# A change to a kernel

A Trainium2 kernel in Tile for eight cores. Each change is traced through the code before it is run; then its result is given, and at the end why.

## The inputs

From the reference program:

~~~python
kernel_name = 'mk_seq_postln_d1_jaxref_r8_f17f9a'
~~~

The reference program's inputs, by name, type and shape, before any split over the cores:

~~~text
L0_attn_x: bfloat16 [1, 1024, 512]
L0_attn_wq: bfloat16 [512, 4096]
L0_attn_wk: bfloat16 [512, 1024]
L0_attn_wv: bfloat16 [512, 1024]
L0_attn_wo: bfloat16 [4096, 512]
L0_ffn_ln_w: bfloat16 [512]
L0_ffn_gate_w: bfloat16 [1792, 512]
L0_ffn_up_w: bfloat16 [1792, 512]
L0_ffn_down_w: bfloat16 [512, 1792]
~~~

## The kernel

This version passes the check below.

~~~python
import numpy as np
import ml_dtypes
import concourse.bass as bass
from concourse import mybir
BF = mybir.dt.bfloat16
F32 = mybir.dt.float32
ALU = mybir.AluOpType
ACTF = mybir.ActivationFunctionType
ET = mybir.EngineType
T, HID, HD, NH = 1024, 512, 128, 4
GROUPS = [list(range(8))]
IT = 112
RMS_EPS = 1e-5
LN_EPS = 1e-5
SCALE = float(1.0 / np.sqrt(HD))
T0 = (5, 0)
NT = (3, 5)
M = (48, 80)
def input_shard_spec():
    c = ("core_a", "core_b", "hbm")
    return {
        "L0_attn_wq": (None, c),
        "L0_attn_wk": (None, c),
        "L0_attn_wv": (None, c),
        "L0_attn_wo": (c, None),
        "L0_ffn_gate_w": (c, None),
        "L0_ffn_up_w": (c, None),
        "L0_ffn_down_w": (None, c),
    }
def _rope_tables():
    THETA, FACTOR, HI_FF, LO_FF, ORIG_MAX = (500000.0, 8.0, 4.0, 1.0, 1024)
    inv = 1.0 / THETA ** (np.arange(0, HD, 2, dtype=np.float64) / HD)
    wavelen = 2.0 * np.pi / inv
    low_wl = ORIG_MAX / LO_FF
    high_wl = ORIG_MAX / HI_FF
    smooth = (ORIG_MAX / wavelen - LO_FF) / (HI_FF - LO_FF)
    scaled = np.where(wavelen > low_wl, inv / FACTOR, inv)
    mid = (wavelen <= low_wl) & (wavelen >= high_wl)
    scaled = np.where(mid, (1 - smooth) * inv / FACTOR + smooth * inv, scaled)
    inv = scaled.astype(np.float32)
    pos = np.arange(T, dtype=np.float32)
    fr = pos[:, None] * inv[None, :]
    emb = np.concatenate([fr, fr], axis=-1)
    return np.cos(emb).T.copy(), np.sin(emb).T.copy()
def _sel():
    sel = np.zeros((128, 5, 80), np.float32)
    for p in range(128):
        for t in range(5):
            sel[p, t, 16 * t + p % 16] = 1.0
    return sel.reshape(128, 400).astype(ml_dtypes.bfloat16)
def kernel(tc, ins, outs):
    nc = tc.nc
    out = outs[0]
    x = ins["L0_attn_x"]
    cos_np, sin_np = _rope_tables()
    sin_np[64:128] *= -1.0
    tab = nc.inline_tensor(
        np.concatenate([cos_np, sin_np], axis=1).astype(ml_dtypes.bfloat16), name="ropetab"
    )
    cst = nc.inline_tensor(_sel(), name="constmats")
    with (
        tc.sbuf_pool(name="w", bufs=1) as wp,
        tc.sbuf_pool(name="pt", bufs=4) as pp,
        tc.sbuf_pool(name="tmp", bufs=2) as tp,
        tc.psum_pool(name="ps_s", bufs=2) as ps_s,
        tc.psum_pool(name="ps_o", bufs=2) as ps_o,
        tc.psum_pool(name="ps_m", bufs=2) as ps_m,
    ):
        warm = wp.tile([128, 512], BF, name="warm")
        nc.vector.memset(warm[:], 0.0)
        warm2 = wp.tile([128, 1], BF, name="warm2")
        ident_t = wp.tile([128, 128], BF, name="ident")
        ident = ident_t[:]
        mask_t = wp.tile([128, 128], BF, name="mask")
        mask = mask_t[:]
        sel = wp.tile([128, 5, 80], BF, name="sel")
        x_sb = wp.tile([128, 8, HID], BF, name="x_sb")
        wq = wp.tile([128, 4, 512], BF, name="wq")
        wk = wp.tile([128, 4, 128], BF, name="wk")
        wv = wp.tile([128, 4, 128], BF, name="wv")
        wo = wp.tile([128, 4, 512], BF, name="wo")
        tabs = wp.tile([128, 2, T], BF, name="tabs")
        gw = wp.tile([IT, 2, HID], BF, name="gw")
        uw = wp.tile([IT, 2, HID], BF, name="uw")
        dw = wp.tile([128, 4, 2 * IT], BF, name="dw")
        lnw = wp.tile([128, 4], BF, name="lnw")
        xres = [wp.tile([M[c], HID], BF, name=f"xres{c}") for c in range(2)]
        nc.gpsimd.memset(ident, 1.0)
        nc.gpsimd.affine_select(
            ident, ident, pattern=[[1, 128]], compare_op=ALU.is_equal, fill=0.0, base=0, channel_multiplier=-1
        )
        nc.gpsimd.memset(mask, 1.0)
        nc.gpsimd.affine_select(
            mask, mask, pattern=[[1, 128]], compare_op=ALU.is_ge, fill=0.0, base=0, channel_multiplier=-1
        )
        slab = wp.tile([128, 2816], BF, name="slab")
        wall = wp.tile([128, 8, 2816], BF, name="wall")
        pieces = (((0, 1), (2,)), ((0, 1, 2, 3, 4),))
        send = [[wp.tile([128, len(p), HID], BF, name=f"send{c}{i}") for i, p in enumerate(pieces[c])] for c in (0, 1)]
        recv = [[wp.tile([128, len(p), HID], BF, name=f"recv{c}{i}") for i, p in enumerate(pieces[c])] for c in (0, 1)]
        res = [wp.tile([M[c], HID], BF, name=f"res{c}") for c in range(2)]
        gat = [wp.tile([M[c], 8, HID], BF, name=f"gat{c}") for c in range(2)]
        mhalf = wp.tile([80, 1], F32, name="mhalf")
        nc.gpsimd.memset(mhalf[:], -0.5)
        v1 = wp.tile([128, 8, 129], BF, name="v1")
        nc.gpsimd.memset(v1[:, :, 128:129], 1.0)
        nc.gpsimd.memset(slab[64:128, 1792:2816], 0.0)
        xT = wp.tile([128, 4, T], BF, name="xT")
        kq = wp.tile([128, 1 + NH, T], BF, name="kq")
        aT = [wp.tile([128, NH, 128 * NT[c]], BF, name=f"aT{c}") for c in range(2)]
        with (
            tc.collective(
                replica_groups=GROUPS,
                shared_outs=[wall[:], gat[0][:], gat[1][:]] + [r[:] for rc in recv for r in rc],
                sems=6,
            ) as cc,
            tc.manual_schedule(engines={ET.PE, ET.SP, ET.Pool}),
        ):
            xv = x[0].rearrange("(t p) h -> p t h", p=128)
            tabv = tab[:, :].rearrange("p (c t) -> p c t", c=2)
            def load_x(eng, t, n=1):
                eng.dma_start(out=x_sb[:, t : t + n, :], in_=xv[:, t : t + n, :])
            load_x(nc.sync, 0)
            load_x(nc.scalar, 1)
            load_x(nc.sync, 2)
            load_x(nc.scalar, 3)
            nc.sync.dma_start(out=wk[:], in_=ins["L0_attn_wk"].rearrange("(p k) n -> p k n", p=128))
            nc.scalar.dma_start(out=wq[:], in_=ins["L0_attn_wq"].rearrange("(p k) n -> p k n", p=128))
            nc.sync.dma_start(out=tabs[:, :, 0:512], in_=tabv[:, :, 0:512])
            load_x(nc.sync, 4, 2)
            load_x(nc.sync, 6, 2)
            nc.sync.dma_start(out=wv[:], in_=ins["L0_attn_wv"].rearrange("(p k) n -> p k n", p=128))
            nc.sync.dma_start(out=tabs[:, :, 512:1024], in_=tabv[:, :, 512:1024])
            def load_gu():
                nc.sync.dma_start(out=lnw[:], in_=ins["L0_ffn_ln_w"].rearrange("(k p) -> p k", p=128))
                nc.sync.dma_start(out=gw[:], in_=ins["L0_ffn_gate_w"].rearrange("(k p) n -> p k n", p=IT))
                nc.sync.dma_start(out=uw[:], in_=ins["L0_ffn_up_w"].rearrange("(k p) n -> p k n", p=IT))
            def load_dw():
                nc.sync.dma_start(out=dw[:], in_=ins["L0_ffn_down_w"].rearrange("(k p) n -> p k n", p=128))
            def load_rest():
                nc.sync.dma_start(out=wo[:], in_=ins["L0_attn_wo"].rearrange("(k p) n -> p k n", p=128))
                nc.sync.dma_start(out=sel[:], in_=cst[:, :].rearrange("p (t m) -> p t m", t=5))
                pid = nc.sync.partition_id()
                xr = x[0].rearrange("(m r) h -> m r h", r=8)
                for c in (1, 0):
                    nc.sync.dma_start(
                        out=xres[c][:],
                        in_=xr[16 * T0[c] : 16 * T0[c] + M[c], bass.ds(pid, 1), :].rearrange("m r h -> m (r h)"),
                    )
            nc.scalar.activation(warm2[:], warm[:, 0:1], ACTF.Exp)
            pw = ps_m.tile([128, 512], F32, name="psm")
            for _ in range(7):
                nc.tensor.matmul(pw[:], warm[:, 0:128], warm[:], start=True, stop=True)
            st = {}
            def xtr(t):
                pool, name = ((ps_s, "pss"), (ps_m, "psm"), (ps_s, "pss"), (ps_o, "pso"))[t // 2]
                pt = pool.tile([128, 4, 128], BF, name=name)
                for k in range(4):
                    nc.tensor.transpose(pt[:, k, :], x_sb[:, t, k : HID : 4], ident)
                if t in (0, 2):
                    nc.vector.tensor_copy(xT[:, :, bass.ts(t, 128)], pt[:])
                else:
                    nc.scalar.copy(xT[:, :, bass.ts(t, 128)], pt[:])
            def proj_rope(i, half, dma=True):
                if dma:
                    ps = ps_s.tile([128, 2, 512], F32, name="pss")
                    pb = [ps[:, b, :] for b in range(2)]
                else:
                    pool, name = ((ps_o, "pso"), (ps_m, "psm"))[i // 2]
                    pb = []
                    for b in range(2):
                        p1 = pool.tile([128, 512], F32, name=name)
                        pb.append(p1[:])
                for b in range(2):
                    ii, hf = (i + b, half) if half is not None else (i, b)
                    for k in range(4):
                        w = wk[:, k, :] if ii == 0 else wq[:, k, 128 * ii - 128 : 128 * ii]
                        nc.tensor.matmul(pb[b], w, xT[:, k, bass.ts(hf, 512)], start=k == 0, stop=k == 3)
                if half is not None:
                    dst = kq[:, i : i + 2, bass.ts(half, 512)]
                    cos, sin = (
                        tabs[:, a, bass.ts(half, 512)].unsqueeze(1).to_broadcast([128, 2, 512]) for a in range(2)
                    )
                else:
                    dst = kq[:, i, :].rearrange("p (b t) -> p b t", b=2)
                    cos, sin = (tabs[:, a, :].rearrange("p (b t) -> p b t", b=2) for a in range(2))
                raw = tp.tile([128, 2, 512], BF, name="raw")
                t1 = tp.tile([128, 2, 512], BF, name="t1")
                t2 = tp.tile([128, 2, 512], BF, name="t2")
                st["t2"] = t2
                if dma:
                    nc.scalar.copy(raw[:], ps[:])
                    u = tp.tile([128, 2, 512], BF, name="u")
                    nc.vector.tensor_mul(u[:], raw[:], sin)
                    nc.sync.dma_start(out=t2[0:64], in_=u[64:128])
                    nc.sync.dma_start(out=t2[64:128], in_=u[0:64])
                    nc.gpsimd.tensor_mul(t1[:], raw[:], cos)
                    nc.vector.tensor_add(dst, t1[:], t2[:])
                else:
                    for b in range(2):
                        nc.scalar.copy(raw[:, b], pb[b])
                        nc.vector.tensor_mul(t2[0:64, b], raw[64:128, b], sin[64:128, b])
                        nc.vector.tensor_mul(t2[64:128, b], raw[0:64, b], sin[0:64, b])
                        nc.vector.tensor_mul(t1[:, b], raw[:, b], cos[:, b])
                        nc.vector.tensor_add(dst[:, b], t1[:, b], t2[:, b])
            def vproj(g):
                pv = ps_m.tile([128, 4, 128], F32, name="psm")
                for t in range(4):
                    for k in range(4):
                        nc.tensor.matmul(
                            pv[:, t, :], xT[:, k, bass.ts(4 * g + t, 128)], wv[:, k, :], start=k == 0, stop=k == 3
                        )
                nc.scalar.copy(v1[:, 4 * g : 4 * g + 4, 0:128], pv[:])
            def slab_gu(wi, wt):
                pt = ps_m.tile([128, 4, 2, IT], BF, name="psm")
                for k in range(4):
                    for i in range(2):
                        nc.tensor.transpose(pt[:, k, i, :], wt[:, i, bass.ts(k, 128)], ident[0:IT, 0:IT])
                nc.vector.tensor_copy(
                    slab[:, 896 * wi : 896 * wi + 896], pt[:].rearrange("p k a b -> p (k a b)")
                )
            def slab_d():
                pt = ps_m.tile([IT, 2, 512], BF, name="psm")
                for i in range(2):
                    for k in range(4):
                        nc.tensor.transpose(pt[:, i, bass.ts(k, 128)], dw[:, k, bass.ts(i, IT)], ident)
                nc.vector.tensor_copy(slab[0:IT, 1792:2816], pt[:].rearrange("p a b -> p (a b)"))
            def gather_w():
                nc.gpsimd.tensor_copy(warm2[:], st["t2"][:, 0, 0:1])
                inc = cc.remote_dma_broadcast_einops(
                    wall[:], slab[:], remote_sem=cc.sems[0], repeat="R p c -> S p R c"
                )
                cc.wait_inc(cc.sems[0], inc, acquire=[wall[:]])
            PLAN = {
                1: (
                    ([(0, 0, 0, 0, 4), (1, 0, 1, 1, 3)], (0, 4, 2)),
                    (
                        [(0, 0, 2, 2, 2), (0, 2, 3, 3, 1), (0, 3, 0, 4, 1)]
                        + [(1, 0, 4, 4, 1), (1, 1, 1, 4, 1), (1, 2, 2, 4, 1), (1, 3, 3, 4, 1)],
                        (0, 2, 3),
                    ),
                ),
                0: (
                    ([(0, 0, 0, 5, 3), (1, 0, 1, 5, 3)], None),
                    ([(0, 0, 2, 5, 3), (1, 0, 3, 5, 3)], None),
                    ([(0, 0, 4, 5, 3), (1, 0, 5, 5, 3)], (3, 1, 1)),
                    ([(0, 0, 6, 6, 2), (0, 2, 7, 7, 1)], (0, 2, 2)),
                ),
            }
            def s_group(c, h, g):
                if g == 0:
                    st[c, h] = dict(P=pp.tile([128, 2816], BF, name="P"), at={}, tot=0)
                d = st[c, h]
                blocks, diag = PLAN[c][g]
                ps = ps_s.tile([128, 2, 512], F32, name="pss")
                n0 = sum(b[4] for b in blocks if b[0] == 0)
                n1 = sum(b[4] for b in blocks if b[0] == 1)
                for bank, o, j, t, n in blocks:
                    nc.tensor.matmul(
                        ps[:, bank, 128 * o : 128 * (o + n)], kq[:, 0, bass.ts(j, 128)],
                        kq[:, 1 + h, 128 * t : 128 * (t + n)], start=True, stop=True,
                    )
                    for i in range(n):
                        d["at"][j, t + i] = d["tot"] + 128 * (n0 * bank + o + i)
                dst = d["P"][:, d["tot"] : d["tot"] + 128 * (n0 + n1)]
                if n0 == n1:
                    dst, src = dst.rearrange("p (b q) -> p b q", b=2), ps[:, :, 0 : 128 * n0]
                else:
                    src = ps[:].rearrange("p a b -> p (a b)")[:, 0 : 128 * (n0 + n1)]
                nc.scalar.activation(dst, src, ACTF.Exp, scale=SCALE)
                if diag:
                    o, step, n = diag
                    o = d["tot"] + 128 * o
                    blk = d["P"][:, o : o + 128 * step * n].rearrange("p (b q) -> p b q", b=n)[:, :, 0:128]
                    nc.vector.tensor_mul(blk, blk, mask.unsqueeze(1).to_broadcast([128, n, 128]))
                d["tot"] += 128 * (n0 + n1)
            def av(c, h, ts):
                d = st[c, h]
                if "an" not in d:
                    d["an"] = pp.tile([128, 5, 128], BF, name="an")
                n, t0 = len(ts), ts[0]
                po = ps_o.tile([128, 3, 129], F32, name="pso")
                for i, ti in enumerate(ts):
                    t = T0[c] + ti
                    for j in range(t + 1):
                        o = d["at"][j, t]
                        nc.tensor.matmul(po[:, i, :], d["P"][:, o : o + 128], v1[:, j, :], start=j == 0, stop=j == t)
                rl = tp.tile([128, 3], F32, name="rl")
                nc.vector.reciprocal(rl[:, 0:n], po[:, 0:n, 128])
                nc.vector.tensor_mul(
                    d["an"][:, t0 : t0 + n, :], po[:, 0:n, 0:128], rl[:, 0:n].unsqueeze(2).to_broadcast([128, n, 128])
                )
            def tr(c, h, ts):
                pt = ps_m.tile([128, 5, 128], BF, name="psm")
                n = len(ts)
                for i, t in enumerate(ts):
                    nc.tensor.transpose(pt[:, i, :], st[c, h]["an"][:, t, :], ident)
                nc.vector.tensor_copy(
                    aT[c][:, h, 128 * ts[0] : 128 * (ts[0] + n)], pt[:, 0:n, :].rearrange("p a b -> p (a b)")
                )
            def oproj(c, t):
                po = ps_m.tile([128, 512], F32, name="psm")
                for h in range(NH):
                    nc.tensor.matmul(
                        po[:], aT[c][:, h, bass.ts(t, 128)], wo[:, h, :], start=h == 0, stop=h == NH - 1
                    )
                i = [t in p for p in pieces[c]].index(True)
                dst = send[c][i][:, t - pieces[c][i][0], :]
                if c == 0 and t == 2:
                    nc.vector.tensor_copy(dst[:, 0:256], po[:, 0:256])
                    nc.scalar.copy(dst[:, 256:512], po[:, 256:512])
                elif t % 2 == 0:
                    nc.vector.tensor_copy(dst, po[:])
                else:
                    nc.scalar.copy(dst, po[:])
                if t == pieces[c][i][-1]:
                    sem = cc.sems[1 + (2 if c == 1 else i)]
                    inc = cc.remote_dma_broadcast_einops(
                        recv[c][i][:].rearrange("p t h -> p (t h)"),
                        send[c][i][:].rearrange("p t h -> p (t h)"),
                        remote_sem=sem,
                        rearrange="R (a S) c -> S (R a) c",
                    )
                    cc.wait_inc(sem, inc, acquire=[recv[c][i][:]])
            def ln(halves, m, dsts):
                s6 = tp.tile([80, 2, 6], F32, name="s6")
                for i in range(2):
                    nc.vector.bn_stats(s6[0:m, i], halves[i])
                mv = tp.tile([80, 2], F32, name="mv")
                nc.vector.bn_aggr(mv[0:m], s6[0:m])
                for dst, rms in dsts:
                    vv = tp.tile([80, 1], F32, name=f"vv{rms}")
                    if rms:
                        nc.vector.tensor_scalar(
                            vv[0:m], mv[0:m, 1:2], 1.0 + RMS_EPS, LN_EPS * RMS_EPS, op0=ALU.mult, op1=ALU.add
                        )
                    else:
                        nc.vector.tensor_scalar_add(vv[0:m], mv[0:m, 1:2], LN_EPS)
                    rs = tp.tile([80, 1], F32, name=f"rs{rms}")
                    nc.gpsimd.tensor_tensor(rs[0:m], vv[0:m], mhalf[0:m], op=ALU.pow)
                    nb = tp.tile([80, 1], F32, name=f"nb{rms}")
                    nc.vector.scalar_tensor_tensor(
                        nb[0:m], rs[0:m], -1.0, mv[0:m, 0:1], op0=ALU.mult, op1=ALU.mult
                    )
                    nc.scalar.activation(
                        dst[:, 256:512], halves[1], ACTF.Identity, scale=rs[0:m], bias=nb[0:m]
                    )
                    nc.vector.tensor_scalar(
                        dst[:, 0:256], halves[0], mv[0:m, 0:1], rs[0:m], op0=ALU.subtract, op1=ALU.mult
                    )
            fs = [{}, {}]
            def ysum(c):
                m = M[c]
                pool, name = ((ps_o, "pso"), (ps_m, "psm"))[c]
                halves = []
                for i in range(2):
                    py_t = pool.tile([128, 256], F32, name=name)
                    halves.append(py_t[0:m, :])
                for i in range(2):
                    py, cs = halves[i], bass.ts(i, 256)
                    nc.tensor.matmul(py, ident[0:m, 0:m], xres[c][:, cs], start=True, stop=False)
                    for k, p in enumerate(pieces[c]):
                        for b, t in enumerate(p):
                            nc.tensor.matmul(
                                py, sel[:, t, 0:m], recv[c][k][:, b, cs], start=False, stop=t == NT[c] - 1
                            )
                nx = tp.tile([80, HID], BF, name="nx")
                z = tp.tile([80, HID], BF, name="z")
                ln(halves, m, [(nx[0:m], 1), (z[0:m], 0)])
                fs[c].update(nx=nx, z=z)
            def nxtr(c):
                m = M[c]
                pool, name = ((ps_s, "pss"), (ps_m, "psm"))[c]
                pt = pool.tile([128, 4, 128], BF, name=name)
                for k in range(4):
                    nc.tensor.transpose(pt[:, k, 0:m], fs[c]["nx"][0:m, bass.ts(k, 128)], ident[0:m, 0:m])
                nxT = tp.tile([128, 4, 80], BF, name="nxT")
                nc.vector.tensor_mul(
                    nxT[:, :, 0:m], pt[:, :, 0:m], lnw[:].unsqueeze(2).to_broadcast([128, 4, m])
                )
                fs[c]["nxT"] = nxT
                fs[c]["hT"] = tp.tile([128, 16, 80], BF, name="hT")
            def gateup(c, q):
                m = M[c]
                nxT, hT = fs[c]["nxT"], fs[c]["hT"]
                if c == 1:
                    pg_t = ps_s.tile([128, 2, 512], F32, name="pss")
                    pg = pg_t[:, :, 0 : 4 * m]
                else:
                    pool, name = ((ps_s, "pss"), (ps_o, "pso"))[q // 2]
                    pg_t = pool.tile([128, 2, 192], F32, name=name)
                    pg = pg_t[:]
                for i in range(4):
                    r, ii = (4 * q + i) // 2, i % 2
                    for w in range(2):
                        for k in range(4):
                            o = 896 * w + k * 224 + ii * IT
                            nc.tensor.matmul(
                                pg[:, w, i * m : i * m + m], wall[:, r, o : o + 128], nxT[:, k, 0:m],
                                start=k == 0, stop=k == 3,
                            )
                g, u = pg[0:IT, 0, :], pg[0:IT, 1, :]
                th = tp.tile([IT, 320], F32, name="th")
                nc.scalar.activation(th[:, 0 : 4 * m], g, ACTF.Tanh, scale=0.5)
                nc.vector.scalar_tensor_tensor(
                    th[:, 0 : 4 * m], th[:, 0 : 4 * m], 1.0, g, op0=ALU.add, op1=ALU.mult
                )
                nc.vector.scalar_tensor_tensor(
                    hT[0:IT, 4 * q : 4 * q + 4, 0:m],
                    th[:, 0 : 4 * m].rearrange("p (a b) -> p a b", a=4),
                    0.5,
                    u.rearrange("p (a b) -> p a b", a=4),
                    op0=ALU.mult, op1=ALU.mult,
                )
            def down(c, q):
                m = M[c]
                if q == 0:
                    fs[c]["pd"] = ps_m.tile([128, 4, 128], F32, name="psm")
                pd = fs[c]["pd"]
                for i in range(4 * q, 4 * q + 4):
                    for hc in range(4):
                        o = 1792 + 512 * (i % 2) + 128 * hc
                        nc.tensor.matmul(
                            pd[:, hc, 0:m], wall[0:IT, i // 2, o : o + 128], fs[c]["hT"][0:IT, i, 0:m],
                            start=i == 0 and hc == 0, stop=i == 15 and hc == 3, skip_group_check=True,
                        )
                if q == 3:
                    yT = tp.tile([128, 4, 80], BF, name="yT")
                    nc.vector.tensor_copy(yT[:, :, 0:m], pd[:, :, 0:m])
                    fs[c]["yT"] = yT
            def back(c):
                m = M[c]
                pool, name = ((ps_o, "pso"), (ps_m, "psm"))[c]
                halves = []
                for i in range(2):
                    pf_t = pool.tile([128, 256], F32, name=name)
                    pf = pf_t[0:m, :]
                    halves.append(pf)
                    nc.tensor.matmul(
                        pf, ident[0:m, 0:m], fs[c]["z"][0:m, bass.ts(i, 256)], start=True, stop=False,
                        skip_group_check=True,
                    )
                    for b in range(2):
                        nc.tensor.matmul(
                            pf[:, bass.ts(b, 128)], fs[c]["yT"][:, 2 * i + b, 0:m], ident, start=False, stop=b == 1,
                            skip_group_check=True,
                        )
                ln(halves, m, [(res[c][:], 0)])
                inc = cc.remote_dma_broadcast_einops(
                    gat[c][:], res[c][:], remote_sem=cc.sems[4 + c], repeat="R p c -> S p R c"
                )
                cc.wait_inc(cc.sems[4 + c], inc, acquire=[gat[c][:]])
                ov = out[0].rearrange("(m r) h -> m r h", r=8)
                nc.sync.dma_start(out=ov[16 * T0[c] : 16 * T0[c] + m], in_=gat[c][:])
            for t in range(4):
                xtr(t)
            proj_rope(0, 0, dma=False)
            proj_rope(2, 0, dma=False)
            load_gu()
            load_dw()
            for t in range(4, 8):
                xtr(t)
            vproj(0)
            slab_gu(0, gw)
            slab_gu(1, uw)
            s_group(1, 0, 0)
            load_rest()
            proj_rope(4, None)
            slab_d()
            s_group(1, 1, 0)
            proj_rope(0, 1)
            s_group(1, 2, 0)
            proj_rope(2, 1)
            vproj(1)
            gather_w()
            s_group(1, 3, 0)
            av(1, 0, (0, 1))
            av(1, 1, (0, 1))
            s_group(1, 0, 1)
            av(1, 2, (0, 1))
            s_group(1, 1, 1)
            av(1, 0, (2, 3, 4))
            av(1, 3, (0, 1))
            s_group(1, 2, 1)
            av(1, 1, (2, 3, 4))
            tr(1, 0, range(5))
            s_group(1, 3, 1)
            av(1, 2, (2, 3, 4))
            tr(1, 1, range(5))
            s_group(0, 0, 0)
            av(1, 3, (2, 3, 4))
            tr(1, 2, range(5))
            s_group(0, 0, 1)
            s_group(0, 0, 2)
            tr(1, 3, range(5))
            oproj(1, 0)
            s_group(0, 0, 3)
            oproj(1, 1)
            for h in range(NH):
                for g in range(4):
                    if h < NH - 1:
                        s_group(0, h + 1, g)
                    if h == 0 and g < 3:
                        oproj(1, g + 2)
                    if g == 1 and h > 0:
                        tr(0, h - 1, range(3))
                    if h == 2 and g == 2:
                        ysum(1)
                    if g == 1:
                        av(0, h, (0, 1))
                    if g == 3:
                        av(0, h, (2,))
            tr(0, 3, (0, 1))
            nxtr(1)
            oproj(0, 0)
            oproj(0, 1)
            tr(0, 3, (2,))
            oproj(0, 2)
            for q in range(3):
                gateup(1, q)
            ysum(0)
            gateup(1, 3)
            for q in range(4):
                down(1, q)
            nxtr(0)
            gateup(0, 0)
            gateup(0, 1)
            back(1)
            gateup(0, 2)
            gateup(0, 3)
            for q in range(4):
                down(0, q)
            back(0)
~~~

## The check

Each version is built for the chip and then run in the instruction-level simulator with its race detector on. The run must end, and the outputs must be finite and agree with the reference within bounds. A version can fail by a data race, a semaphore race, a deadlock, NaN or inf, wrong values, a read of memory that it has not written, or a refusal by the build. The simulator fills memory that was never written with NaN and refuses most reads of bytes that still belong to an earlier tile. Tile gives a tile its slot at its first write; tiles of one tag take their slots in the order in which the code first writes them, while other ready work may be reordered; a deadlock over slots is found when the kernel is built.

## Change 1, to the kernel above

~~~diff
--- before.py
+++ after.py
@@ -102,6 +102,7 @@
         gat = [wp.tile([M[c], 8, HID], BF, name=f"gat{c}") for c in range(2)]
         mhalf = wp.tile([80, 1], F32, name="mhalf")
         nc.gpsimd.memset(mhalf[:], -0.5)
+        lnwc = wp.tile([128, 4], F32, name="lnwc")
         v1 = wp.tile([128, 8, 129], BF, name="v1")
         nc.gpsimd.memset(v1[:, :, 128:129], 1.0)
         nc.gpsimd.memset(slab[64:128, 1792:2816], 0.0)
@@ -114,7 +115,7 @@
                 shared_outs=[wall[:], gat[0][:], gat[1][:]] + [r[:] for rc in recv for r in rc],
                 sems=6,
             ) as cc,
-            tc.manual_schedule(engines={ET.PE, ET.SP, ET.Pool}),
+            tc.manual_schedule(engines={ET.PE, ET.SP}),
         ):
             xv = x[0].rearrange("(t p) h -> p t h", p=128)
             tabv = tab[:, :].rearrange("p (c t) -> p c t", c=2)
@@ -133,6 +134,7 @@
             nc.sync.dma_start(out=tabs[:, :, 512:1024], in_=tabv[:, :, 512:1024])
             def load_gu():
                 nc.sync.dma_start(out=lnw[:], in_=ins["L0_ffn_ln_w"].rearrange("(k p) -> p k", p=128))
+                nc.gpsimd.tensor_scalar_mul(lnwc[:], lnw[:], float((1.0 + RMS_EPS) ** -0.5))
                 nc.sync.dma_start(out=gw[:], in_=ins["L0_ffn_gate_w"].rearrange("(k p) n -> p k n", p=IT))
                 nc.sync.dma_start(out=uw[:], in_=ins["L0_ffn_up_w"].rearrange("(k p) n -> p k n", p=IT))
             def load_dw():
@@ -149,7 +151,7 @@
                     )
             nc.scalar.activation(warm2[:], warm[:, 0:1], ACTF.Exp)
             pw = ps_m.tile([128, 512], F32, name="psm")
-            for _ in range(7):
+            for _ in range(6):
                 nc.tensor.matmul(pw[:], warm[:, 0:128], warm[:], start=True, stop=True)
             st = {}
             def xtr(t):
@@ -161,48 +163,23 @@
                     nc.vector.tensor_copy(xT[:, :, bass.ts(t, 128)], pt[:])
                 else:
                     nc.scalar.copy(xT[:, :, bass.ts(t, 128)], pt[:])
-            def proj_rope(i, half, dma=True):
-                if dma:
-                    ps = ps_s.tile([128, 2, 512], F32, name="pss")
-                    pb = [ps[:, b, :] for b in range(2)]
-                else:
-                    pool, name = ((ps_o, "pso"), (ps_m, "psm"))[i // 2]
-                    pb = []
-                    for b in range(2):
-                        p1 = pool.tile([128, 512], F32, name=name)
-                        pb.append(p1[:])
-                for b in range(2):
-                    ii, hf = (i + b, half) if half is not None else (i, b)
-                    for k in range(4):
-                        w = wk[:, k, :] if ii == 0 else wq[:, k, 128 * ii - 128 : 128 * ii]
-                        nc.tensor.matmul(pb[b], w, xT[:, k, bass.ts(hf, 512)], start=k == 0, stop=k == 3)
-                if half is not None:
-                    dst = kq[:, i : i + 2, bass.ts(half, 512)]
-                    cos, sin = (
-                        tabs[:, a, bass.ts(half, 512)].unsqueeze(1).to_broadcast([128, 2, 512]) for a in range(2)
-                    )
-                else:
-                    dst = kq[:, i, :].rearrange("p (b t) -> p b t", b=2)
-                    cos, sin = (tabs[:, a, :].rearrange("p (b t) -> p b t", b=2) for a in range(2))
+            def proj_rope(i, half, psum, pool_t1=False):
+                pool, name = psum
                 raw = tp.tile([128, 2, 512], BF, name="raw")
                 t1 = tp.tile([128, 2, 512], BF, name="t1")
                 t2 = tp.tile([128, 2, 512], BF, name="t2")
-                st["t2"] = t2
-                if dma:
-                    nc.scalar.copy(raw[:], ps[:])
-                    u = tp.tile([128, 2, 512], BF, name="u")
-                    nc.vector.tensor_mul(u[:], raw[:], sin)
-                    nc.sync.dma_start(out=t2[0:64], in_=u[64:128])
-                    nc.sync.dma_start(out=t2[64:128], in_=u[0:64])
-                    nc.gpsimd.tensor_mul(t1[:], raw[:], cos)
-                    nc.vector.tensor_add(dst, t1[:], t2[:])
-                else:
-                    for b in range(2):
-                        nc.scalar.copy(raw[:, b], pb[b])
-                        nc.vector.tensor_mul(t2[0:64, b], raw[64:128, b], sin[64:128, b])
-                        nc.vector.tensor_mul(t2[64:128, b], raw[0:64, b], sin[0:64, b])
-                        nc.vector.tensor_mul(t1[:, b], raw[:, b], cos[:, b])
-                        nc.vector.tensor_add(dst[:, b], t1[:, b], t2[:, b])
+                for b in range(2):
+                    ii, hf = (i + b, half) if half is not None else (i, b)
+                    ps = pool.tile([128, 512], F32, name=name)
+                    for k in range(4):
+                        w = wk[:, k, :] if ii == 0 else wq[:, k, 128 * ii - 128 : 128 * ii]
+                        nc.tensor.matmul(ps[:], w, xT[:, k, bass.ts(hf, 512)], start=k == 0, stop=k == 3)
+                    cos, sin = (tabs[:, a, bass.ts(hf, 512)] for a in range(2))
+                    nc.scalar.copy(raw[:, b], ps[:])
+                    (nc.gpsimd if pool_t1 else nc.vector).tensor_mul(t1[:, b], raw[:, b], cos)
+                    nc.vector.tensor_mul(t2[0:64, b], raw[64:128, b], sin[64:128])
+                    nc.vector.tensor_mul(t2[64:128, b], raw[0:64, b], sin[0:64])
+                    nc.vector.tensor_add(kq[:, ii, bass.ts(hf, 512)], t1[:, b], t2[:, b])
             def vproj(g):
                 pv = ps_m.tile([128, 4, 128], F32, name="psm")
                 for t in range(4):
@@ -226,7 +203,6 @@
                         nc.tensor.transpose(pt[:, i, bass.ts(k, 128)], dw[:, k, bass.ts(i, IT)], ident)
                 nc.vector.tensor_copy(slab[0:IT, 1792:2816], pt[:].rearrange("p a b -> p (a b)"))
             def gather_w():
-                nc.gpsimd.tensor_copy(warm2[:], st["t2"][:, 0, 0:1])
                 inc = cc.remote_dma_broadcast_einops(
                     wall[:], slab[:], remote_sem=cc.sems[0], repeat="R p c -> S p R c"
                 )
@@ -328,34 +304,35 @@
                     nc.vector.bn_stats(s6[0:m, i], halves[i])
                 mv = tp.tile([80, 2], F32, name="mv")
                 nc.vector.bn_aggr(mv[0:m], s6[0:m])
-                for dst, rms in dsts:
-                    vv = tp.tile([80, 1], F32, name=f"vv{rms}")
-                    if rms:
-                        nc.vector.tensor_scalar(
-                            vv[0:m], mv[0:m, 1:2], 1.0 + RMS_EPS, LN_EPS * RMS_EPS, op0=ALU.mult, op1=ALU.add
-                        )
-                    else:
-                        nc.vector.tensor_scalar_add(vv[0:m], mv[0:m, 1:2], LN_EPS)
+                for dst, rms, both in dsts:
                     rs = tp.tile([80, 1], F32, name=f"rs{rms}")
-                    nc.gpsimd.tensor_tensor(rs[0:m], vv[0:m], mhalf[0:m], op=ALU.pow)
+                    eps = LN_EPS * RMS_EPS / (1.0 + RMS_EPS) if rms else LN_EPS
+                    nc.gpsimd.scalar_tensor_tensor(
+                        rs[0:m], mv[0:m, 1:2], eps, mhalf[0:m], op0=ALU.add, op1=ALU.pow
+                    )
                     nb = tp.tile([80, 1], F32, name=f"nb{rms}")
                     nc.vector.scalar_tensor_tensor(
                         nb[0:m], rs[0:m], -1.0, mv[0:m, 0:1], op0=ALU.mult, op1=ALU.mult
                     )
-                    nc.scalar.activation(
-                        dst[:, 256:512], halves[1], ACTF.Identity, scale=rs[0:m], bias=nb[0:m]
-                    )
-                    nc.vector.tensor_scalar(
-                        dst[:, 0:256], halves[0], mv[0:m, 0:1], rs[0:m], op0=ALU.subtract, op1=ALU.mult
-                    )
+                    for i in (1, 0):
+                        d = dst[:, bass.ts(i, 256)]
+                        if i == 0 and both:
+                            nc.vector.tensor_scalar(
+                                d, halves[0], mv[0:m, 0:1], rs[0:m], op0=ALU.subtract, op1=ALU.mult
+                            )
+                        else:
+                            nc.scalar.activation(d, halves[i], ACTF.Identity, scale=rs[0:m], bias=nb[0:m])
             fs = [{}, {}]
             def ysum(c):
                 m = M[c]
-                pool, name = ((ps_o, "pso"), (ps_m, "psm"))[c]
-                halves = []
-                for i in range(2):
-                    py_t = pool.tile([128, 256], F32, name=name)
-                    halves.append(py_t[0:m, :])
+                if c == 1:
+                    py_t = ps_m.tile([128, 2, 256], F32, name="psm")
+                    halves = [py_t[0:m, i] for i in range(2)]
+                else:
+                    halves = []
+                    for i in range(2):
+                        py_t = ps_o.tile([128, 256], F32, name="pso")
+                        halves.append(py_t[0:m, :])
                 for i in range(2):
                     py, cs = halves[i], bass.ts(i, 256)
                     nc.tensor.matmul(py, ident[0:m, 0:m], xres[c][:, cs], start=True, stop=False)
@@ -366,7 +343,7 @@
                             )
                 nx = tp.tile([80, HID], BF, name="nx")
                 z = tp.tile([80, HID], BF, name="z")
-                ln(halves, m, [(nx[0:m], 1), (z[0:m], 0)])
+                ln(halves, m, [(nx[0:m], 1, True), (z[0:m], 0, False)])
                 fs[c].update(nx=nx, z=z)
             def nxtr(c):
                 m = M[c]
@@ -376,7 +353,7 @@
                     nc.tensor.transpose(pt[:, k, 0:m], fs[c]["nx"][0:m, bass.ts(k, 128)], ident[0:m, 0:m])
                 nxT = tp.tile([128, 4, 80], BF, name="nxT")
                 nc.vector.tensor_mul(
-                    nxT[:, :, 0:m], pt[:, :, 0:m], lnw[:].unsqueeze(2).to_broadcast([128, 4, m])
+                    nxT[:, :, 0:m], pt[:, :, 0:m], lnwc[:].unsqueeze(2).to_broadcast([128, 4, m])
                 )
                 fs[c]["nxT"] = nxT
                 fs[c]["hT"] = tp.tile([128, 16, 80], BF, name="hT")
@@ -415,7 +392,8 @@
             def down(c, q):
                 m = M[c]
                 if q == 0:
-                    fs[c]["pd"] = ps_m.tile([128, 4, 128], F32, name="psm")
+                    pool, name = ((ps_s, "pss"), (ps_m, "psm"))[c]
+                    fs[c]["pd"] = pool.tile([128, 4, 128], F32, name=name)
                 pd = fs[c]["pd"]
                 for i in range(4 * q, 4 * q + 4):
                     for hc in range(4):
@@ -440,12 +418,13 @@
                         pf, ident[0:m, 0:m], fs[c]["z"][0:m, bass.ts(i, 256)], start=True, stop=False,
                         skip_group_check=True,
                     )
+                for i in range(2):
                     for b in range(2):
                         nc.tensor.matmul(
-                            pf[:, bass.ts(b, 128)], fs[c]["yT"][:, 2 * i + b, 0:m], ident, start=False, stop=b == 1,
-                            skip_group_check=True,
+                            halves[i][:, bass.ts(b, 128)], fs[c]["yT"][:, 2 * i + b, 0:m], ident, start=False,
+                            stop=b == 1, skip_group_check=True,
                         )
-                ln(halves, m, [(res[c][:], 0)])
+                ln(halves, m, [(res[c][:], 0, True)])
                 inc = cc.remote_dma_broadcast_einops(
                     gat[c][:], res[c][:], remote_sem=cc.sems[4 + c], repeat="R p c -> S p R c"
                 )
@@ -454,8 +433,9 @@
                 nc.sync.dma_start(out=ov[16 * T0[c] : 16 * T0[c] + m], in_=gat[c][:])
             for t in range(4):
                 xtr(t)
-            proj_rope(0, 0, dma=False)
-            proj_rope(2, 0, dma=False)
+            O, Mm, S = (ps_o, "pso"), (ps_m, "psm"), (ps_s, "pss")
+            proj_rope(0, 0, O)
+            proj_rope(2, 0, Mm)
             load_gu()
             load_dw()
             for t in range(4, 8):
@@ -465,18 +445,18 @@
             slab_gu(1, uw)
             s_group(1, 0, 0)
             load_rest()
-            proj_rope(4, None)
+            proj_rope(0, 1, O)
             slab_d()
+            gather_w()
             s_group(1, 1, 0)
-            proj_rope(0, 1)
+            proj_rope(2, 1, Mm, True)
             s_group(1, 2, 0)
-            proj_rope(2, 1)
+            proj_rope(4, None, O, True)
             vproj(1)
-            gather_w()
+            s_group(1, 0, 1)
+            av(1, 0, (0, 1))
             s_group(1, 3, 0)
-            av(1, 0, (0, 1))
             av(1, 1, (0, 1))
-            s_group(1, 0, 1)
             av(1, 2, (0, 1))
             s_group(1, 1, 1)
             av(1, 0, (2, 3, 4))
@@ -512,9 +492,9 @@
                         av(0, h, (2,))
             tr(0, 3, (0, 1))
             nxtr(1)
+            tr(0, 3, (2,))
             oproj(0, 0)
             oproj(0, 1)
-            tr(0, 3, (2,))
             oproj(0, 2)
             for q in range(3):
                 gateup(1, q)
~~~

### Trace

**Step 1. The diff in order.**
- A new SBUF tile `lnwc` [128,4] F32 is added, 16 bytes a partition before padding.
- `manual_schedule` loses `ET.Pool`, so the order of Pool work now comes from Tile.
- `load_gu` adds a Pool multiply, `lnw` → `lnwc`.
- The warm matmuls go from 7 to 6.
- `proj_rope` is rewritten: one PSUM bank per half, in a pool passed in; tags `raw`, `t1`, `t2`; no `u`, no DMA swap.
- `gather_w` loses its `warm2` copy from `st["t2"]`.
- `ln`: `vv` is gone; `rs` comes from one Pool `scalar_tensor_tensor`; triples carry `both`.
- `ysum(1)` uses one `psm` tile [128,2,256] instead of two tiles.
- `nxtr` multiplies by `lnwc`.
- `down(0)` accumulates in a `pss` slot.
- `back` issues both z matmuls before the y matmuls.
- The driver reorders the projections, `gather_w`, `s_group(1,3,0)`, `s_group(1,0,1)` and `tr(0,3,(2,))`.

**Step 2. `lnwc`: writer, reader, value.** The writer is `nc.gpsimd.tensor_scalar_mul(lnwc[:], lnw[:], ...)`, traced after the DMA into `lnw`; the first reader is `nxtr(1)`, traced much later. Both are tile accesses, so Tile adds the waits. Does the algebra hold? Before, the scale was (v(1+r)+e·r)^-0.5. Now `rs` is (v + e·r/(1+r))^-0.5, and `lnwc` carries (1+r)^-0.5. The product is the same. For `rms`=0, `eps` is `LN_EPS` and no factor is due, because z never meets `lnwc`. Values agree.

**Step 3. The Pool pow.** `scalar_tensor_tensor(rs, mv[0:m,1:2], eps, mhalf, op0=add, op1=pow)` gives (v+eps)^(-0.5). All operands are SBUF [m,1] from partition 0, so the Trainium skill's ban on Pool touching PSUM is not met. `ALU.pow` already ran on Pool through `tensor_tensor`. Whether the Pool form of this instruction is accepted by the build, the Trainium skill does not say; nothing printed refuses it. This remains a residual risk.

**Step 4. `proj_rope` indices.** `proj_rope(0,0,O)`: b=0 has ii=0, `wk`, hf=0; b=1 has ii=1, `wq[:, k, 0:128]`. `proj_rope(2,1,Mm,True)` writes `kq` rows 2 and 3, columns 512..1023. `proj_rope(4,None,O,True)` has ii=4, hf=0 then 1, weights `wq[:, k, 384:512]`. The five (row pair, half) calls cover all of `kq`: rows 0–1 both halves, 2–3 both, 4 both. Sign and swap: `t2[0:64]` takes `raw[64:128]*sin[64:128]`, the form that the old non-DMA branch used, with sin rows 64:128 negated. Both SBUF inputs start at partition 64, then both at 0, so each pair shares a quadrant. The Pool `t1` multiply reads `raw` and `tabs`, both SBUF.

**Step 5. Does every `s_group` follow its `kq` writer in trace order?**
- `s_group(1,0,0)`: rows 0 and 1, t 0..3, half 0: written by `proj_rope(0,0,O)`.
- `s_group(1,1,0)` and `(1,2,0)`: rows 2 and 3, half 0: `proj_rope(2,0,Mm)`.
- `s_group(1,0,1)`: j=4 or t=4 needs rows 0 and 1 in half 1: `proj_rope(0,1,O)`, earlier.
- `s_group(1,3,0)`: row 4: `proj_rope(4,None,...)`, earlier.
- `s_group(1,1,1)`: row 2 half 1: `proj_rope(2,1,...)`.

`av(1,0,(0,1))` reads `v1` blocks 0 and 1, written by `vproj(0)`, and `at` entries from group 0. `P` tiles are still first written in head order 0,1,2,3 in four slots, so `s_group(0,0,0)` waits only for `av(1,0,(2,3,4))`, already ahead of it on PE.

**Step 6. PSUM slots with PE in fixed order.** Banks are 2×2 for `pss`, 2 for `pso`, 2 for `psm`: 8 in all, unchanged. Each projection tile is filled by four matmuls and released by `nc.scalar.copy(raw[:, b], ps[:])`, which needs no later PE work. `pso` order: xtr(6), xtr(7), two tiles of (0,1), two of (4,None), then `av`; each reuse waits on ACT or DVE reads of older PE work. The `raw`, `t1`, `t2` rings of two end at the add into `kq`, also free of later PE work.

The tail of `pss`: nxtr(0), gateup(0,0), gateup(0,1), pd(0). pd(0) takes the slot of gateup(0,0), whose readers are Tanh and two DVE ops. For `psm`: oproj(0,2), pd(1), then the two `back(1)` tiles; the second waits for the `yT` copy, which follows `down(1,3)`, ahead on PE. For `pso`, `back(0)` waits for the readers of gateup(0,2) and (0,3). No cycle appears.

**Step 7. Two groups in one bank in `ysum(1)`.** The halves occupy bytes 0..1023 and 1024..2047 of one bank. Does the second `start=True` destroy the first sum? Group i=0 runs the identity matmul and five `sel` matmuls, the last with `stop=t == 4`, before i=1 begins. The Trainium skill's PSUM page states that `first_mm` clears bits and not data, and only harms a group still open. Group 0 is finished, so its sum stays.

Bank conflicts: `bn_stats` on half 0 is traced after all matmuls; then ACT reads half 1 and DVE half 0 in that same bank, which the chip would flag if simultaneous. Tile serializes same-bank accesses of two engines within one tensor, so they are ordered.

**Step 8. `back`.** Two tiles, two banks. z with `start=True` in each, then two y matmuls with `start=False` over disjoint 128-column parts. No start intervenes in either bank between z and y. The sums are as before.

**Step 9. Pool off manual, `gather_w` earlier.** `slab` columns 0..1791 come from two `slab_gu`, 1792..2815 from the memset and `slab_d`; all are traced before the new call, so the send has its RAW edges. The removed `warm2` copy wrote nothing that anyone reads; its wait only delayed Pool. `wall` has no earlier writer on a peer.

Could Pool now place a wait ahead of its own send? Each pair names the same destination, as in `acquire=[wall[:]]`, and each send is traced first; six distinct semaphores serve six transfers, so no increments mix. The bodies of these calls are not printed, so the exact edge is unseen. Sends depend on PE, ACT, DVE work and on Pool work traced before them; the pow of `ln` in `ysum(1)` needs only `oproj(1,4)`'s transfer. No cross-core cycle is shown.

**Step 10. Remaining places.** `tr(0,3,(2,))` still follows `av(0,3,(2,))` and precedes `oproj(0,2)`. `st["t2"]` has no reader left. z has `both` False, so ACT writes columns 256..511 and then 0..255: all 512. `nxT` takes one PSUM input and one SBUF input. SBUF use falls: `u` and `vv` go.

**Step 11. Weighing.** No fault was followed to a failure. The riskiest new access is the shared bank in `ysum(1)`, closed by `stop=t == NT[c] - 1` on group 0 before the second start. The residual doubts are the Pool `scalar_tensor_tensor` and the freed Pool order around the collectives. The forecast is a pass.

Verdict before the run: it passes the check (chance of passing: 80 in 100).

### Result

The version was refused by the build.

~~~text
ValueError: I-822: Engine Pool is invalid for TensorScalarPtr instruction. Must be DVE. A scalar_tensor_tensor runs only on the Vector engine (DVE), and the compiler refuses the program. Use nc.vector.scalar_tensor_tensor
~~~

## Trying a fix

Step 3 of the trace left this open as a residual risk. The message settles it: Pool is invalid for the TensorScalarPtr instruction made by `nc.gpsimd.scalar_tensor_tensor` in `ln`. The repair needs `eps` added on the Vector engine and only the `ALU.pow` kept on Pool.

~~~diff
--- before.py
+++ after.py
@@ -308,7 +308,7 @@
                     rs = tp.tile([80, 1], F32, name=f"rs{rms}")
                     eps = LN_EPS * RMS_EPS / (1.0 + RMS_EPS) if rms else LN_EPS
-                    nc.gpsimd.scalar_tensor_tensor(
-                        rs[0:m], mv[0:m, 1:2], eps, mhalf[0:m], op0=ALU.add, op1=ALU.pow
-                    )
+                    vv = tp.tile([80, 1], F32, name=f"vv{rms}")
+                    nc.vector.tensor_scalar_add(vv[0:m], mv[0:m, 1:2], eps)
+                    nc.gpsimd.tensor_tensor(rs[0:m], vv[0:m], mhalf[0:m], op=ALU.pow)
                     nb = tp.tile([80, 1], F32, name=f"nb{rms}")
                     nc.vector.scalar_tensor_tensor(
~~~

Both replacement forms ran in the passing kernel: `tensor_scalar_add` on the Vector engine and `tensor_tensor` with `ALU.pow` on Pool. The folded constant in `eps` and `lnwc` stays. The `vv` tiles return at their old size. The refusal may have hidden another fault: `tensor_scalar_mul` on Pool in `load_gu` is new, and so are the freed Pool order and the earlier `gather_w`. No slot cycle is seen, so a pass is likelier. Chance of passing: 80 in 100.

The patched version passed the check.

The run confirms that the version builds and passes with the add and the power split; it was not run on a chip. The patch cures the fault and gives up only the one-instruction form of `rs`; the rest of the change stays. "The repair needs `eps` added on the Vector engine and only the `ALU.pow` kept on Pool" is too strong: the run shows that this form passes, not that no other form would.

## Why change 1 failed

The deciding rule comes from the message: a `scalar_tensor_tensor` runs only on the Vector engine. Operand shapes and memories do not matter, since the engine alone is refused. The calls for `nb`, `th` and `hT` already use `nc.vector`. Before the change `ln` kept within the rule: the Vector engine made `vv`, and Pool took only the power, through `tensor_tensor`. With the patch `rs` is still (v + eps)^-0.5.

On a chip. The build refuses this version, so no program exists and nothing reaches a chip.

The trace in hindsight. Step 3 stopped short. It reached the right call, remarked that "`ALU.pow` already ran on Pool through `tensor_tensor`", and left acceptance by the build as a residual risk because "nothing printed refuses it". That precedent covers the ALU operation in another instruction; it says nothing of whether Pool accepts `scalar_tensor_tensor`. Step 11 repeated the doubt but ranked the shared bank of `ysum(1)` as the riskiest access.

The printed code offered a sign: the kernel before the change issues every `scalar_tensor_tensor` on `nc.vector`, and reaches Pool for the power only with `tensor_tensor`. That contrast is a hint, not proof; the ban itself had to be known.

Step 9 left open whether Pool could "place a wait ahead of its own send". By default `cc.wait_inc` itself executes nothing and holds no engine; this core's later accesses to the `acquire` buffers wait. The change's other Pool compute calls stand in the patched version, which passed: `tensor_mul` into `t1`, now one per half for two projections, and the new `tensor_scalar_mul` into `lnwc`. Step 6's `pso` order leaves out the two tiles of `proj_rope(0, 0, O)`, which come before xtr(6); its conclusion stands, because those tiles too are released by `nc.scalar.copy(raw[:, b], ps[:])`.

To carry over. When a change fuses two operations into one instruction on Pool, check that Pool accepts that instruction itself; an ALU operation already running there inside `tensor_tensor` does not make `scalar_tensor_tensor` legal.
